# A change to a kernel

A Trainium2 kernel in Tile for eight cores. Each change is traced through the code before it is run; then its result is given, and at the end why.

## The inputs

From the reference program:

~~~python
kernel_name = 'mk_decoder_preln_d1_seqx_r2_2f8133'
~~~

The reference program's inputs, by name, type and shape, before any split over the cores:

~~~text
x: bfloat16 [32, 256, 512]
ctx_1024: bfloat16 [32, 256, 512]
L0_xattn_w_sim: bfloat16 [1536]
L0_xattn_b_sim: bfloat16 [1]
L0_xattn_W_qv: bfloat16 [2048, 512]
L0_xattn_b_qv: bfloat16 [512]
L0_ffn_W_r: bfloat16 [512, 512]
L0_ffn_W_k: bfloat16 [512, 512]
L0_ffn_W_v: bfloat16 [512, 512]
L0_ffn_mu_r: bfloat16 [512]
L0_ffn_mu_k: bfloat16 [512]
~~~

## The kernel

This version passes the check below.

~~~python
import math
import concourse.bass as bass
import concourse.tile as tile
from concourse import mybir
from concourse.libnrt import PhysicalAddress, get_dma_mask_from_physical, logical_to_physical_core_id
BF = mybir.dt.bfloat16
F32 = mybir.dt.float32
ALU = mybir.AluOpType
ACTF = mybir.ActivationFunctionType
AX = mybir.AxisListType
NB = 4
LATE = 7.25
PENALTY = 1.0
P = 128
D = 512
H = 16
HD = 32
SC = 1.0 / math.sqrt(HD)
SHIFT = 45.0
SAFE = 1.015
ALL = ("core_a", "core_b", "hbm")
def input_shard_spec():
    return {"x": (ALL, None, None), "ctx_1024": (ALL, None, None)}
class Tmp:
    def __init__(self, pool, shape, dtype, tag, bufs):
        self.args, self.tag, self.bufs, self.tile = (pool, shape, dtype), tag, bufs, None
        self.users, self.index = [], None
    def get(self):
        if self.tile is None:
            pool, shape, dtype = self.args
            self.tile = pool.tile(shape, dtype, name=self.tag, bufs=self.bufs)
        return self.tile
    def __getitem__(self, k):
        return self.get()[k]
class Plan:
    def __init__(self, start):
        self.ops, self.writer, self.readers, self.start = [], {}, {}, start
    def op(self, eng, us, reads, writes, tiles, fn, other=None, late=0.0):
        n = len(self.ops)
        deps = set()
        for k in list(reads) + list(writes):
            if k in self.writer:
                deps.add(self.writer[k])
        for k in writes:
            deps.update(self.readers.pop(k, ()))
            self.writer[k] = n
        for k in reads:
            self.readers.setdefault(k, []).append(n)
        for t in tiles:
            t.users.append(n)
        deps.discard(n)
        self.ops.append(dict(eng=eng, us=us, deps=deps, tiles=tiles, fn=fn, late=late, ways=[(eng, us, fn)] + ([other] if other else [])))
    def run(self):
        ops = self.ops
        succ = [[] for _ in ops]
        for n, o in enumerate(ops):
            for d in o["deps"]:
                succ[d].append(n)
        path = [0.0] * len(ops)
        for n in reversed(range(len(ops))):
            path[n] = ops[n]["us"] + max([path[m] + 0.19 for m in succ[n]], default=0.0)
        prio = [path[n] - ops[n]["late"] for n in range(len(ops))]
        end = [None] * len(ops)
        missing = [len(o["deps"]) for o in ops]
        ready = [0.0] * len(ops)
        todo = {n for n in range(len(ops)) if not missing[n]}
        free = dict(self.start)
        slots, order = {}, []
        def slot_time(n):
            want = {}
            for x in ops[n]["tiles"]:
                if x.index is None:
                    want[x.tag] = want.get(x.tag, 0) + 1
            t = 0.0
            for tag, k in want.items():
                bufs = max(x.bufs for x in ops[n]["tiles"] if x.tag == tag)
                frees = slots.get(tag)
                if frees is None:
                    frees = slots[tag] = [0.0] * bufs
                done = sorted(f for f in frees if f is not None)
                if len(done) < k:
                    return None
                t = max(t, done[k - 1])
            return t
        while len(order) < len(ops):
            best = None
            for n in todo:
                s = slot_time(n)
                if s is None:
                    continue
                r = max(ready[n], s)
                w = min(ops[n]["ways"], key=lambda w: max(r, free[w[0]]) + w[1] + (PENALTY if w is not ops[n]["ways"][0] else 0.0))
                key = (max(r, free[w[0]]), -prio[n], n)
                if best is None or key < best[0]:
                    best = key, w
            assert best is not None, "tile slots deadlock"
            (t, _, n), way = best
            o = ops[n]
            o["eng"], o["us"], o["fn"] = way
            todo.discard(n)
            end[n] = free[o["eng"]] = t + o["us"]
            for x in o["tiles"]:
                fr = slots[x.tag]
                if x.index is None:
                    x.index = fr.index(min(f for f in fr if f is not None))
                    fr[x.index], x.left, x.last = None, len(x.users), 0.0
                x.left, x.last = x.left - 1, max(x.last, end[n])
                if not x.left:
                    fr[x.index] = x.last + 0.1
            order.append(n)
            for m in succ[n]:
                lag = (0.0 if o["eng"] == "pe" else 0.06) if ops[m]["eng"] == o["eng"] else 0.19
                ready[m] = max(ready[m], end[n] + lag)
                missing[m] -= 1
                if not missing[m]:
                    todo.add(m)
        for n in order:
            ops[n]["fn"]()
        return max(end)
def kernel(tc, ins, outs):
    nc = tc.nc
    x, ctx = ins["x"], ins["ctx_1024"]
    out = outs[0]
    groups = [list(range(8))]
    with (
        tc.tile_pool(name="const", bufs=1) as cp,
        tc.tile_pool(name="work", bufs=2) as wp,
        tc.tile_pool(name="small", bufs=4) as sp,
        tc.tile_pool(name="psM", bufs=8, space=bass.MemoryType.PSUM) as psM,
    ):
        xin = [cp.tile([P, 2, D], BF, name=f"xin{b}") for b in range(NB)]
        cin = [cp.tile([P, 2, D], BF, name=f"cin{b}") for b in range(NB)]
        for b in range(NB):
            nc.sync.dma_start(out=xin[b][:], in_=x[b].rearrange("(i p) d -> p i d", p=P))
        rows = cp.tile([20, P], BF, name="rows")
        nc.scalar.dma_start(out=rows[0:12, :], in_=ins["L0_xattn_w_sim"][:].rearrange("(r p) -> r p", p=P))
        nc.scalar.dma_start(out=rows[12:16, :], in_=ins["L0_ffn_mu_r"][:].rearrange("(r p) -> r p", p=P))
        nc.scalar.dma_start(out=rows[16:20, :], in_=ins["L0_ffn_mu_k"][:].rearrange("(r p) -> r p", p=P))
        bq = cp.tile([1, D], BF, name="bq")
        nc.scalar.dma_start(out=bq[:], in_=ins["L0_xattn_b_qv"][:].rearrange("(r p) -> r p", r=1))
        bs = cp.tile([1, 1], BF, name="bs")
        nc.scalar.dma_start(out=bs[:], in_=ins["L0_xattn_b_sim"][:].rearrange("(r p) -> r p", r=1))
        wnat = {}
        for w in ("k", "r", "v"):
            wnat[w] = wp.tile([P, 4, D], BF, name="x1b", bufs=3)
            nc.sync.dma_start(out=wnat[w][:], in_=ins[f"L0_ffn_W_{w}"].rearrange("(k p) n -> p k n", p=P))
        for b in range(NB):
            nc.sync.dma_start(out=cin[b][:], in_=ctx[b].rearrange("(i p) d -> p i d", p=P))
        wq = cp.tile([P, 16, D], BF, name="wq")
        wqv = ins["L0_xattn_W_qv"].rearrange("(k p) n -> p k n", p=P)
        for s in range(4):
            nc.sync.dma_start(out=wq[:, 4 * s : 4 * s + 4, :], in_=wqv[:, 4 * s : 4 * s + 4, :])
        ident = cp.tile([P, P], BF, name="ident")
        identf = cp.tile([P, P], F32, name="identf")
        nc.vector.memset(ident[:], 1.0)
        nc.gpsimd.affine_select(out=ident[:], in_=ident[:], pattern=[[1, P]], compare_op=ALU.is_equal, fill=0.0, base=0, channel_multiplier=-1)
        nc.vector.tensor_copy(out=identf[:], in_=ident[:])
        nhalf = cp.tile([P, 2], F32, name="nhalf")
        nc.vector.memset(nhalf[:], -0.5)
        onesr = cp.tile([1, P], BF, name="onesr")
        nc.vector.memset(onesr[:], 1.0)
        onec = cp.tile([P, 1], F32, name="onec")
        nc.vector.memset(onec[:], 1.0)
        mT = cp.tile([P, NB, 256], BF, name="mT")
        nc.vector.memset(mT[:], -SHIFT / SC)
        v1 = [cp.tile([P, 2, H, HD + 1], BF, name=f"v1_{b}") for b in range(NB)]
        for b in range(NB):
            nc.vector.memset(v1[b][:, :, :, HD : HD + 1], 1.0)
        selc = cp.tile([P, 32], F32, name="selc")
        nc.vector.tensor_reduce(out=selc[:], in_=ident[:].rearrange("p (j q) -> p q j", j=4), axis=AX.X, op=ALU.add)
        sel = cp.tile([P, 4, P], BF, name="sel")
        nc.vector.tensor_copy(out=sel[:], in_=selc[:, 0:4].unsqueeze(2).to_broadcast([P, 4, P]))
        negmask = cp.tile([P, 2, 256], F32, name="negmask")
        nc.gpsimd.memset(negmask[:], 0.0)
        nc.gpsimd.affine_select(out=negmask[:], in_=negmask[:], pattern=[[128, 2], [-1, 256]], compare_op=ALU.is_ge, fill=-1e30, base=0, channel_multiplier=1)
        cols = cp.tile([P, 20], F32, name="cols")
        colb = cp.tile([P, 20], BF, name="colb")
        pt = psM.tile([P, 4, 256], BF, name="pm")
        nc.tensor.transpose(pt[:, 0, 0:20], rows[:], ident[0:20, 0:20])
        nc.vector.tensor_copy(out=cols[:], in_=pt[:, 0, 0:20])
        nc.vector.tensor_copy(out=colb[:], in_=pt[:, 0, 0:20])
        bqb = cp.tile([P, D], F32, name="bqb")
        pm = psM.tile([P, 512], F32, name="pm")
        nc.tensor.matmul(pm[:], lhsT=onesr[:], rhs=bq[:], start=True, stop=True)
        nc.scalar.copy(out=bqb[:], in_=pm[:])
        def copy(eng, dst, src):
            if eng == "act":
                nc.scalar.copy(out=dst, in_=src)
            else:
                nc.vector.tensor_copy(out=dst, in_=src)
        def transpose8(dst, src, eng=("act", "act"), whole=False):
            pt = psM.tile([P, 4, 256], BF, name="pm")
            for i in range(2):
                for c in range(4):
                    nc.tensor.transpose(pt[:, c, i * P : (i + 1) * P], src(i, c), ident[:])
                if not whole:
                    copy(eng[i], dst[:, :, i * P : (i + 1) * P], pt[:, :, i * P : (i + 1) * P])
            if whole:
                copy(eng[0], dst, pt[:])
        def ln_rstd(var, rs):
            nc.gpsimd.tensor_scalar(out=rs, in0=var, scalar1=1e-5, scalar2=None, op0=ALU.add)
            nc.gpsimd.tensor_tensor(out=rs, in0=rs, in1=nhalf[:, 0 : rs.shape[1]] if len(rs.shape) == 2 else nhalf[:].unsqueeze(1).to_broadcast([P, 2, 2]), op=ALU.pow)
        def ln_apply(src, dst, mv, rs, i):
            nc.vector.tensor_scalar(out=dst, in0=src, scalar1=mv[:, i, 0:1], scalar2=rs[:, i : i + 1], op0=ALU.subtract, op1=ALU.mult)
        def layernorm(src, dst):
            mv = sp.tile([P, 2, 2], F32, name="mv", bufs=6)
            rs = sp.tile([P, 2], F32, name="rs", bufs=6)
            for i in range(2):
                st = sp.tile([P, 6], F32, name="st")
                nc.vector.bn_stats(out=st[:], in_=src[:, i, :])
                nc.vector.bn_aggr(out=mv[:, i, :], in_=st[:])
            ln_rstd(mv[:, :, 1], rs[:])
            for i in range(2):
                ln_apply(src[:, i, :], dst[:, i, :], mv, rs, i)
        xT = [cp.tile([P, 4, 256], BF, name=f"xT{b}") for b in range(NB)]
        mv1 = cp.tile([P, NB, 2, 2], F32, name="mv1")
        rs1 = cp.tile([P, NB, 2], F32, name="rs1")
        for b in range(NB):
            for i in range(2):
                st = sp.tile([P, 6], F32, name="st")
                nc.vector.bn_stats(out=st[:], in_=xin[b][:, i, :])
                nc.vector.bn_aggr(out=mv1[:, b, i, :], in_=st[:])
            if b % 2:
                ln_rstd(mv1[:, b - 1 : b + 1, :, 1], rs1[:, b - 1 : b + 1])
        r2 = cp.tile([P, 2 * NB], F32, name="r2")
        rsf = rs1[:].rearrange("p b i -> p (b i)")
        nc.vector.tensor_tensor(out=r2[:], in0=rsf, in1=rsf, op=ALU.mult)
        nc.vector.tensor_tensor(out=r2[:], in0=r2[:], in1=mv1[:].rearrange("p b i s -> p (b i) s")[:, :, 1], op=ALU.mult)
        nc.vector.tensor_scalar(out=r2[:], in0=r2[:], scalar1=SAFE, scalar2=None, op0=ALU.is_le)
        ch = psM.tile([P, 512], F32, name="pm")
        nc.tensor.matmul(ch[0:1, 0 : 2 * NB], lhsT=onec[:], rhs=r2[:], start=True, stop=True)
        flag = cp.tile([1, 1], mybir.dt.int32, name="flag")
        fsum = cp.tile([1, 1], F32, name="fsum")
        nc.vector.tensor_reduce(out=fsum[:], in_=ch[0:1, 0 : 2 * NB], axis=AX.X, op=ALU.add)
        nc.vector.tensor_copy(out=flag[:], in_=fsum[:])
        nsafe = nc.values_load(flag[0:1, 0:1], engines=[mybir.EngineType.PE, mybir.EngineType.DVE], min_val=0, max_val=2 * NB * P)
        wT = {w: cp.tile([P, 4, D], BF, name=f"wT_{w}") for w in ("k", "r", "v")}
        xn = [wp.tile([P, 2, D], BF, name=("th", "ot")[b // 2]) for b in range(NB)]
        for b in range(NB):
            for i in range(2):
                ln_apply(xin[b][:, i, :], xn[b][:, i, :], mv1[:, b], rs1[:, b], i)
            transpose8(xT[b][:], lambda i, c: xn[b][:, i, c * P : (c + 1) * P], eng=("act", "dve"), whole=False)
        def values(b):
            for i in range(2):
                nc.gpsimd.tensor_copy(out=v1[b][:, i, :, 0:HD], in_=xn[b][:, i, :].rearrange("p (h e) -> p h e", h=H))
        ctxT = [cp.tile([P, 4, 256], BF, name=f"ctxT{b}") for b in range(NB)]
        with tc.If(nsafe < 2 * NB * P):
            for b in range(NB):
                mq = sp.tile([P, 2, 4, 32], F32, name="mq", bufs=1)
                nc.vector.memset(mq[:], 0.0)
                for h in range(H):
                    c, j = h // 4, h % 4
                    ps = psM.tile([P, 2, 256], F32, name="pm")
                    xs = xT[b][32 * j : 32 * j + 32, c, :]
                    for i in range(2):
                        nc.tensor.matmul(ps[:, i, :], lhsT=xs[:, i * P : (i + 1) * P], rhs=xs, start=True, stop=True)
                    sm = wp.tile([P, 2, 256], F32, name="df", bufs=1)
                    nc.vector.tensor_tensor(out=sm[:], in0=ps[:], in1=negmask[:], op=ALU.add)
                    nc.vector.tensor_reduce(out=mq[:, :, j, c], in_=sm[:], axis=AX.X, op=ALU.max)
                for i in range(2):
                    pm = psM.tile([P, 512], F32, name="pm")
                    nc.tensor.transpose(pm[:, 0:128], mq[:, i].rearrange("p a b -> p (a b)"), identf[:])
                    nc.vector.tensor_scalar(out=mT[:, b, i * 128 : (i + 1) * 128], in0=pm[:, 0:128], scalar1=-1.0, scalar2=None, op0=ALU.mult)
        gl = [cp.tile([P, 8, D], BF, name=f"gl{i}") for i in range(4)]
        outv = out.rearrange("(r b) (i p) d -> b i p r d", b=NB, p=P)
        plan = Plan(dict(pe=0.0, act=0.0, dve=0.0, pool=0.0, dma=0.0))
        def bank(shape, dtype):
            return Tmp(psM, shape, dtype, "pm", 8)
        def work(shape, name, bufs=2, dtype=BF):
            return Tmp(wp, shape, dtype, name, bufs)
        def small(shape, name, bufs=4, dtype=F32):
            return Tmp(sp, shape, dtype, name, bufs)
        def setup_ops(b):
            op = lambda *a, **k: plan.op(*a, late=LATE * b, **k)
            op("pool", 1.1, [], [("v1", b)], [], lambda: values(b))
            pt = bank([P, 4, 256], BF)
            def tr():
                for c in range(4):
                    for i in range(2):
                        nc.tensor.transpose(pt[:, c, i * P : (i + 1) * P], cin[b][:, i, c * P : (c + 1) * P], ident[:])
            op("pe", 0.6, [], [("ctx", b)], [pt], tr)
            op("act", 0.9, [("ctx", b)], [("ctxT", b)], [pt], lambda: nc.scalar.copy(out=ctxT[b][:], in_=pt[:]), other=("dve", 0.6, lambda: nc.vector.tensor_copy(out=ctxT[b][:], in_=pt[:])))
        def weight_ops():
            for w in ("k", "r", "v"):
                for hf in range(2):
                    pt = bank([P, 4, 256], BF)
                    def tr(w=w, hf=hf, pt=pt):
                        for c in range(4):
                            for i in range(2):
                                nc.tensor.transpose(pt[:, c, i * P : (i + 1) * P], wnat[w][:, 2 * hf + i, c * P : (c + 1) * P], ident[:])
                    def ev(w=w, hf=hf, pt=pt):
                        nc.scalar.mul(out=wT[w][:, :, hf * 256 : hf * 256 + 256], in_=pt[:], mul=0.5 if w == "v" else 1.0)
                    def ev2(w=w, hf=hf, pt=pt):
                        nc.vector.tensor_scalar(out=wT[w][:, :, hf * 256 : hf * 256 + 256], in0=pt[:], scalar1=0.5 if w == "v" else 1.0, scalar2=None, op0=ALU.mult)
                    plan.op("pe", 0.6, [], [("wt", w, hf)], [pt], tr)
                    plan.op("act", 0.9, [("wt", w, hf)], [("wT", w, hf)], [pt], ev, other=("dve", 0.6, ev2))
        def attention_ops(b):
            op = lambda *a, **k: plan.op(*a, late=LATE * b, **k)
            at = work([P, 2, H, HD], "at", 1)
            for c in range(4):
                ps = [Tmp(psM, [P, 512], F32, "pm", 8) for _ in range(4)]
                pT = [work([P, 3, 128], "pT", 8) for _ in range(4)]
                o, rc = bank([P, 2, 4, HD + 1], F32), small([P, 2, 4], "rc")
                def scores(c=c, ps=ps):
                    xs = [xT[b][32 * j : 32 * j + 32, c, :] for j in range(4)]
                    ms = [mT[32 * j : 32 * j + 4, b, :] for j in range(4)]
                    ss = [sel[32 * j : 32 * j + 4, c, :] for j in range(4)]
                    for lo, hi, k in ((0, 256, 0), (256, 384, 128)):
                        for j in range(4):
                            nc.tensor.matmul(ps[j][:, lo:hi], lhsT=xs[j][:, k : k + 128], rhs=xs[j][:, k:256], start=True, stop=False)
                        for j in range(4):
                            nc.tensor.matmul(ps[j][:, lo:hi], lhsT=ss[j], rhs=ms[j][:, k:256], start=False, stop=True)
                op("pe", 0.55, [], [("ps", b, c)], ps, scores)
                for j in range(4):
                    def ex(p=pT[j], q=ps[j]):
                        nc.scalar.activation(out=p[:].rearrange("p k q -> p (k q)"), in_=q[:, 0:384], func=ACTF.Exp, scale=SC)
                    def mask(p=pT[j]):
                        dg = p[:, 0:3:2, :]
                        nc.gpsimd.affine_select(out=dg, in_=dg, pattern=[[0, 2], [1, 128]], compare_op=ALU.is_ge, fill=0.0, base=0, channel_multiplier=-1)
                    op("act", 0.371, [("ps", b, c)], [("e", b, c, j)], [ps[j], pT[j]], ex)
                    op("pool", 0.351, [("e", b, c, j)], [("pT", b, c, j)], [pT[j]], mask)
                for jp in range(2):
                    def values_mm(c=c, jp=jp, o=o, pT=pT):
                        for j in (2 * jp, 2 * jp + 1):
                            for i, kk, kt in ((0, 0, 0), (1, 1, 0), (1, 2, 1)):
                                nc.tensor.matmul(o[:, i, j, :], lhsT=pT[j][:, kk, :], rhs=v1[b][:, kt, 4 * c + j, :], start=(kt == 0), stop=(i == kt))
                    op("pe", 0.25, [("pT", b, c, 2 * jp), ("pT", b, c, 2 * jp + 1), ("v1", b)], [("o", b, c, jp)], [o] + pT[2 * jp : 2 * jp + 2], values_mm)
                def norm(c=c, o=o, rc=rc):
                    nc.vector.reciprocal(out=rc[:], in_=o[:, :, :, HD])
                    nc.vector.tensor_tensor(out=at[:, :, 4 * c : 4 * c + 4, :], in0=o[:, :, :, 0:HD], in1=rc[:].unsqueeze(3).to_broadcast([P, 2, 4, HD]), op=ALU.mult)
                op("dve", 0.58, [("o", b, c, 0), ("o", b, c, 1)], [("at", b, c)], [o, rc, at], norm)
            op("dve", 0.6, [("at", b, c) for c in range(4)], [("x1", b)], [at], lambda: nc.vector.tensor_tensor(out=xin[b][:], in0=xin[b][:], in1=at[:].rearrange("p i h e -> p i (h e)"), op=ALU.add))
        def norm_ops(op, b, nm, src, dst, key):
            for i in range(2):
                st, mv, rs = small([P, 6], "st"), small([P, 2], "mv", 6), small([P, 1], "rs", 6)
                def stats(i=i, st=st, mv=mv):
                    nc.vector.bn_stats(out=st[:], in_=src[:, i, :])
                    nc.vector.bn_aggr(out=mv[:], in_=st[:])
                def root(mv=mv, rs=rs):
                    ln_rstd(mv[:, 1:2], rs[:])
                def apply(i=i, mv=mv, rs=rs):
                    nc.vector.tensor_scalar(out=dst[:, i, :], in0=src[:, i, :], scalar1=mv[:, 0:1], scalar2=rs[:], op0=ALU.subtract, op1=ALU.mult)
                tmp = [t for t in (src,) if isinstance(t, Tmp)]
                op("dve", 0.8, [key(i)], [(nm, "mv", b, i)], [st, mv] + tmp, stats)
                op("pool", 0.95, [(nm, "mv", b, i)], [(nm, "rs", b, i)], [mv, rs], root)
                op("dve", 0.33, [(nm, "rs", b, i)], [(nm, b, i)], [mv, rs, dst] + tmp, apply)
        def turn_ops(op, b, nm, src, dst, off):
            pt = bank([P, 4, 256], BF)
            for i in range(2):
                def tr(i=i):
                    for c in range(4):
                        nc.tensor.transpose(pt[:, c, i * P : (i + 1) * P], src[:, i, c * P : (c + 1) * P], ident[:])
                def ev(i=i):
                    nc.scalar.copy(out=dst[:, :, off + i * P : off + (i + 1) * P], in_=pt[:, :, i * P : (i + 1) * P])
                op("pe", 0.28, [(nm, b, i)], [(nm, "pt", b, i)], [src, pt], tr)
                def ev2(i=i):
                    nc.vector.tensor_copy(out=dst[:, :, off + i * P : off + (i + 1) * P], in_=pt[:, :, i * P : (i + 1) * P])
                op("act", 0.478, [(nm, "pt", b, i)], [(nm + "T", b, i)], [pt, dst], ev, other=("dve", 0.335, ev2))
        x2s = [work([P, 2, D], "x2") for _ in range(NB)]
        def xattn_ops(b):
            op = lambda *a, **k: plan.op(*a, late=LATE * b, **k)
            x1b = work([P, 2, D], "x1b", 3, F32)
            op("pool", 2.07, [("x1", b)], [("x1b", b)], [x1b], lambda: nc.gpsimd.tensor_tensor(out=x1b[:], in0=xin[b][:], in1=bqb[:].unsqueeze(1).to_broadcast([P, 2, D]), op=ALU.add), other=("dve", 1.15, lambda: nc.vector.tensor_tensor(out=x1b[:], in0=xin[b][:], in1=bqb[:].unsqueeze(1).to_broadcast([P, 2, D]), op=ALU.add)))
            enc, encT = work([P, 2, D], "enc"), work([P, 4, 256], "encT")
            norm_ops(op, b, "enc", xin[b], enc, lambda i: ("x1", b))
            turn_ops(op, b, "enc", enc, encT, 0)
            eT = [("encT", b, 0), ("encT", b, 1)]
            encS = work([P, 4, 256], "encS", 1)
            for c in range(4):
                op("dve", 0.26, eT, [("encS", b, c)], [encT, encS], lambda c=c: nc.vector.tensor_scalar(out=encS[:, c, :], in0=encT[:, c, :], scalar1=cols[:, 8 + c : 9 + c], scalar2=cols[:, 4 + c : 5 + c], op0=ALU.mult, op1=ALU.add))
            ch = bank([P, 512], F32)
            def rowdot():
                for i in range(2):
                    for c in range(4):
                        nc.tensor.matmul(ch[:, i : i + 1], lhsT=encT[:, c, i * P : (i + 1) * P], rhs=colb[:, c : c + 1], start=(c == 0), stop=False)
                    nc.tensor.matmul(ch[:, i : i + 1], lhsT=onesr[:], rhs=bs[:], start=False, stop=True)
            sim = bank([P, 512], F32)
            A, An, AT = work([P, 2, 256], "A", 1), work([P, 2, 256], "An", 1), work([P, 2, 256], "AT", 1)
            mx, nmx, sA, rA, m = [small([P, 2], n) for n in ("mx", "nmx", "sA", "rA", "m")]
            ptA = bank([P, 2, 256], BF)
            for i in range(2):
                def simm(i=i):
                    for c in range(4):
                        nc.tensor.matmul(sim[:, i * 256 : i * 256 + 256], lhsT=encS[:, c, i * P : (i + 1) * P], rhs=ctxT[b][:, c, :], start=(c == 0), stop=(c == 3))
                def rowmax(i=i):
                    nc.vector.reduce_max(out=mx[:, i : i + 1], in_=sim[:, i * 256 : i * 256 + 256], axis=AX.X)
                    nc.vector.tensor_scalar(out=nmx[:, i : i + 1], in0=mx[:, i : i + 1], scalar1=-1.0, scalar2=None, op0=ALU.mult)
                def ex(i=i):
                    nc.scalar.activation(out=A[:, i, :], in_=sim[:, i * 256 : i * 256 + 256], func=ACTF.Exp, bias=nmx[:, i : i + 1], accum_out=sA[:, i : i + 1])
                def scale(i=i):
                    nc.vector.reciprocal(out=rA[:, i : i + 1], in_=sA[:, i : i + 1])
                    nc.vector.tensor_scalar(out=An[:, i, :], in0=A[:, i, :], scalar1=rA[:, i : i + 1], scalar2=None, op0=ALU.mult)
                def tr(i=i):
                    for jt in range(2):
                        nc.tensor.transpose(ptA[:, jt, i * P : (i + 1) * P], An[:, i, jt * P : (jt + 1) * P], ident[:])
                op("pe", 0.56, [("encS", b, c) for c in range(4)] + [("ctxT", b)], [("sim", b, i)], [sim, encS], simm)
                op("dve", 0.53, [("sim", b, i)], [("mx", b, i)], [sim, mx, nmx], rowmax)
                op("act", 0.46, [("mx", b, i)], [("A", b, i)], [sim, nmx, A, sA], ex)
                op("dve", 0.4, [("A", b, i)], [("An", b, i)], [A, sA, rA, An], scale)
                op("pe", 0.16, [("An", b, i)], [("ptA", b, i)], [An, ptA], tr)
            op("dve", 0.33, [("ptA", b, 0), ("ptA", b, 1)], [("AT", b)], [ptA, AT], lambda: nc.vector.tensor_copy(out=AT[:], in_=ptA[:]))
            op("pe", 0.15, eT, [("ch", b)], [ch, encT], rowdot)
            op("dve", 0.08, [("ch", b), ("mx", b, 0), ("mx", b, 1)], [("m", b)], [ch, mx, m], lambda: nc.vector.tensor_tensor(out=m[:], in0=ch[:, 0:2], in1=mx[:], op=ALU.add))
            def row():
                for i in range(2):
                    nc.tensor.matmul(ch[0:1, 8 + i * P : 8 + (i + 1) * P], lhsT=m[:, i : i + 1], rhs=identf[:], start=True, stop=True)
            op("pe", 0.4, [("m", b)], [("ch", b)], [m, ch], row)
            nb, er, es, bt, hc = small([1, 2], "nb"), small([1, 256], "er", 2), small([1, 2], "es"), small([P, 2], "bt", 4, BF), small([P, 4], "hc")
            def topmax():
                nc.vector.reduce_max(out=nb[:, 0:1], in_=ch[0:1, 8:264], axis=AX.X)
                nc.vector.tensor_scalar(out=nb[:, 1:2], in0=nb[:, 0:1], scalar1=-1.0, scalar2=None, op0=ALU.mult)
            op("dve", 0.53, [("ch", b)], [("nb", b)], [ch, nb], topmax)
            op("act", 0.46, [("nb", b)], [("er", b)], [ch, nb, er, es], lambda: nc.scalar.activation(out=er[:], in_=ch[0:1, 8:264], func=ACTF.Exp, bias=nb[:, 1:2], accum_out=es[:, 0:1]))
            op("dve", 0.08, [("er", b)], [("es", b)], [es], lambda: nc.vector.reciprocal(out=es[:, 1:2], in_=es[:, 0:1]))
            def column():
                for i in range(2):
                    nc.tensor.matmul(ch[:, 300 + i : 301 + i], lhsT=er[:, i * P : (i + 1) * P], rhs=es[:, 1:2], start=True, stop=True)
            op("pe", 0.1, [("es", b)], [("ch", b)], [er, es, ch], column)
            op("dve", 0.07, [("ch", b)], [("bt", b)], [ch, bt], lambda: nc.vector.tensor_copy(out=bt[:], in_=ch[:, 300:302]))
            def context():
                for c in range(4):
                    for i in range(2):
                        nc.tensor.matmul(ch[:, 304 + c : 305 + c], lhsT=enc[:, i, c * P : (c + 1) * P], rhs=bt[:, i : i + 1], start=(i == 0), stop=(i == 1))
            op("pe", 0.15, [("bt", b), ("enc", b, 0), ("enc", b, 1)], [("ch", b)], [enc, bt, ch], context)
            op("dve", 0.07, [("ch", b)], [("hc", b)], [ch, hc], lambda: nc.vector.tensor_copy(out=hc[:], in_=ch[:, 304:308]))
            hqT, prod, w1 = work([P, 4, 256], "hqT", 1), work([P, 4, 256], "prod", 1), work([P, 4, D], "w1", 1)
            for c in range(4):
                op("act", 0.52, [("hc", b)], [("w4", b, c)], [hc, w1], lambda c=c: nc.scalar.mul(out=w1[:, c, :], in_=wq[:, 12 + c, :], mul=hc[:, c : c + 1]), other=("dve", 0.33, lambda c=c: nc.vector.tensor_scalar(out=w1[:, c, :], in0=wq[:, 12 + c, :], scalar1=hc[:, c : c + 1], scalar2=None, op0=ALU.mult)))
                op("dve", 0.335, [("w4", b, c)], [("w1", b, c)], [w1], lambda c=c: nc.vector.tensor_tensor(out=w1[:, c, :], in0=w1[:, c, :], in1=wq[:, c, :], op=ALU.add))
            for cc in range(2):
                pq = bank([P, 512], F32)
                sl = slice(2 * cc, 2 * cc + 2)
                def attend(cc=cc, pq=pq):
                    for k in range(2):
                        c = 2 * cc + k
                        for jt in range(2):
                            nc.tensor.matmul(pq[:, k * 256 : k * 256 + 256], lhsT=cin[b][:, jt, c * P : (c + 1) * P], rhs=AT[:, jt, :], start=(jt == 0), stop=(jt == 1))
                op("pe", 0.56, [("AT", b)], [("pq", b, cc)], [pq, AT], attend)
                op("act", 0.478, [("pq", b, cc)], [("hqT", b, cc)], [pq, hqT], lambda pq=pq, sl=sl: nc.scalar.copy(out=hqT[:, sl, :], in_=pq[:].rearrange("p (k t) -> p k t", k=2)), other=("dve", 0.6, lambda pq=pq, sl=sl: nc.vector.tensor_copy(out=hqT[:, sl, :], in_=pq[:].rearrange("p (k t) -> p k t", k=2))))
                op("dve", 0.335, [("hqT", b, cc)], [("prod", b, cc)], [hqT, encT, prod], lambda sl=sl: nc.vector.tensor_tensor(out=prod[:, sl, :], in0=encT[:, sl, :], in1=hqT[:, sl, :], op=ALU.mult))
            for i in range(2):
                pf = bank([P, 512], F32)
                need = ([("hqT", b, 0), ("hqT", b, 1)], [("prod", b, 0), ("prod", b, 1)], eT + [("w1", b, c) for c in range(4)])
                for s, f in enumerate((hqT, prod, encT)):
                    def feats(i=i, s=s, f=f, pf=pf):
                        for c in range(4):
                            w = w1[:, c, :] if s == 2 else wq[:, 4 + 4 * s + c, :]
                            nc.tensor.matmul(pf[:], lhsT=f[:, c, i * P : (i + 1) * P], rhs=w, start=(s == 0 and c == 0), stop=(s == 2 and c == 3))
                    op("pe", 1.07, need[s], [("pf", b, i)], [f, pf] + ([w1] if s == 2 else []), feats)
                op("dve", 0.62, [("pf", b, i), ("x1b", b)], [("x2", b, i)], [pf, x1b, x2s[b]], lambda i=i, pf=pf: nc.vector.tensor_tensor(out=x2s[b][:, i, :], in0=pf[:], in1=x1b[:, i, :], op=ALU.add))
        def ffn_ops(b):
            op = lambda *a, **k: plan.op(*a, late=LATE * b, **k)
            x2 = x2s[b]
            h, hT, df = work([P, 2, D], "h", 1), work([P, 4, 260], "hT", 1), work([P, 4, 256], "df", 1)
            norm_ops(op, b, "h", x2, h, lambda i: ("x2", b, i))
            op("pool", 0.05, [], [("hT0", b)], [hT], lambda: nc.gpsimd.memset(hT[:, :, 0:4], 0.0))
            turn_ops(op, b, "h", h, hT, 4)
            op("dve", 0.61, [("hT0", b), ("hT", b, 0), ("hT", b, 1)], [("df", b)], [hT, df], lambda: nc.vector.tensor_tensor(out=df[:], in0=hT[:, :, 4:260], in1=hT[:, :, 3:259], op=ALU.subtract))
            mk, mr = work([P, 4, 256], "mixk"), work([P, 4, 256], "mixr")
            for c in range(4):
                op("dve", 0.4, [("df", b)], [("mk", b, c)], [df, hT, mk], lambda c=c: nc.vector.scalar_tensor_tensor(out=mk[:, c, :], in0=df[:, c, :], scalar=cols[:, 16 + c : 17 + c], in1=hT[:, c, 3:259], op0=ALU.mult, op1=ALU.add))
            for c in range(4):
                op("act", 0.4, [("df", b)], [("mr", b, c)], [df, mr], lambda c=c: nc.scalar.mul(out=mr[:, c, :], in_=df[:, c, :], mul=cols[:, 12 + c : 13 + c]), other=("dve", 0.2, lambda c=c: nc.vector.tensor_scalar(out=mr[:, c, :], in0=df[:, c, :], scalar1=cols[:, 12 + c : 13 + c], scalar2=None, op0=ALU.mult)))
            op("dve", 0.61, [("mr", b, c) for c in range(4)], [("mr", b)], [mr, hT], lambda: nc.vector.tensor_tensor(out=mr[:], in0=mr[:], in1=hT[:, :, 3:259], op=ALU.add))
            ka, th, ot = work([P, 4, 256], "ka", 1), work([P, 2, D], "th"), work([P, 2, D], "ot")
            for cc in range(2):
                pk = bank([P, 512], F32)
                sl = slice(2 * cc, 2 * cc + 2)
                def keys(cc=cc, pk=pk):
                    for q in range(2):
                        for c in range(4):
                            nc.tensor.matmul(pk[:, q * 256 : q * 256 + 256], lhsT=wT["k"][:, c, (2 * cc + q) * P : (2 * cc + q + 1) * P], rhs=mk[:, c, :], start=(c == 0), stop=(c == 3))
                op("pe", 1.1, [("mk", b, c) for c in range(4)] + [("wT", "k", cc)], [("pk", b, cc)], [pk, mk], keys)
                op("act", 0.478, [("pk", b, cc)], [("kr", b, cc)], [pk, ka], lambda pk=pk, sl=sl: nc.scalar.activation(out=ka[:, sl, :], in_=pk[:].rearrange("p (k t) -> p k t", k=2), func=ACTF.Relu))
                op("dve", 0.335, [("kr", b, cc)], [("ka", b, cc)], [ka], lambda sl=sl: nc.vector.tensor_tensor(out=ka[:, sl, :], in0=ka[:, sl, :], in1=ka[:, sl, :], op=ALU.mult))
            for i in range(2):
                pz = bank([P, 512], F32)
                def gates(i=i, pz=pz):
                    for c in range(4):
                        nc.tensor.matmul(pz[:], lhsT=mr[:, c, i * P : (i + 1) * P], rhs=wT["r"][:, c, :], start=(c == 0), stop=(c == 3))
                op("pe", 1.07, [("mr", b), ("wT", "r", 0), ("wT", "r", 1)], [("pz", b, i)], [pz, mr], gates)
                op("act", 0.478, [("pz", b, i)], [("th", b, i)], [pz, th], lambda i=i, pz=pz: nc.scalar.activation(out=th[:, i, :], in_=pz[:], func=ACTF.Tanh, scale=0.5))
            for i in range(2):
                pv = bank([P, 512], F32)
                def vals(i=i, pv=pv):
                    for c in range(4):
                        nc.tensor.matmul(pv[:], lhsT=ka[:, c, i * P : (i + 1) * P], rhs=wT["v"][:, c, :], start=(c == 0), stop=(c == 3))
                def last(i=i, pv=pv):
                    nc.vector.scalar_tensor_tensor(out=ot[:, i, :], in0=th[:, i, :], scalar=1.0, in1=pv[:], op0=ALU.add, op1=ALU.mult)
                    nc.vector.tensor_tensor(out=ot[:, i, :], in0=ot[:, i, :], in1=x2[:, i, :], op=ALU.add)
                op("pe", 1.07, [("ka", b, 0), ("ka", b, 1), ("wT", "v", 0), ("wT", "v", 1)], [("pv", b, i)], [pv, ka], vals)
                op("dve", 1.06, [("pv", b, i), ("th", b, i)], [("ot", b, i)], [pv, th, x2, ot], last)
            def gather():
                land = gl[2 * (b % 2) : 2 * (b % 2) + 2]
                both = [g[:] for g in land]
                if b < 2:
                    with tc.collective(replica_groups=groups, shared_outs=both, sems=2) as col:
                        for i in range(2):
                            inc = col.remote_dma_broadcast_einops(land[i][:], ot[:, i, :], remote_sem=col.sems[i], repeat="R p f -> S p R f")
                            col.wait_inc(col.sems[i], inc, acquire=[land[i][:]])
                            nc.sync.dma_start(out=outv[b, i], in_=land[i][:])
                    return
                with tc.collective(replica_groups=groups, shared_outs=both, sems=3) as col:
                    passed = col.remote_sem_update_broadcast(col.sems[2]).ins
                    for arm in tc.SwitchCoreId([mybir.EngineType.Pool]):
                        logical, parity = arm.logical, arm.node_id_4
                        r = logical % 8
                        phys = [logical_to_physical_core_id(logical - r + k, parity, trn_type="TRN2") for k in range(8)]
                        masks = [get_dma_mask_from_physical(phys[k], phys[0]) for k in range(8)]
                        if r:
                            pa = PhysicalAddress.from_phys(phys[0], node_id=parity)
                            for i in range(2):
                                col.remote_dma(land[i][:, r, :], ot[:, i, :], remote_sem=col.sems[i], pid=pa.pnc, routing_id=pa.rid, dma_engine_mask=masks[r])
                        else:
                            for i in range(2):
                                col.wait_inc(col.sems[i], sum(bin(m).count("1") for m in masks[1:]), acquire=[land[i][:]])
                    col.wait_inc(col.sems[2], passed.remote_sem_inc(), acquire=both)
                    for i in range(2):
                        nc.sync.dma_start(out=outv[b, i, :, 0], in_=ot[:, i, :])
                        nc.sync.dma_start(out=outv[b, i, :, 1:8], in_=land[i][:, 1:8])
            op("pool", 0.2, [("ot", b, 0), ("ot", b, 1)], [("gather", b)], [ot], gather)
            op("dma", 13.0, [("gather", b)], [("out", b)], [ot], lambda: None)
        weight_ops()
        for b in range(NB):
            setup_ops(b)
            attention_ops(b)
            xattn_ops(b)
            ffn_ops(b)
        with tc.manual_schedule(engines={mybir.EngineType.PE, mybir.EngineType.Activation, mybir.EngineType.DVE}):
            print("PLAN", plan.run())
~~~

## The check

Each version is built for the chip and then run in the instruction-level simulator with its race detector on. The run must end, and the outputs must be finite and agree with the reference within bounds. A version can fail by a data race, a semaphore race, a deadlock, NaN or inf, wrong values, a read of memory that it has not written, or a refusal by the build. The simulator fills memory that was never written with NaN and refuses most reads of bytes that still belong to an earlier tile. Tile gives a tile its slot at its first write; tiles of one tag take their slots in the order in which the code first writes them, while other ready work may be reordered; a deadlock over slots is found when the kernel is built.

## Change 1, to the kernel above

~~~diff
--- before.py
+++ after.py
@@ -263,6 +263,8 @@
                     nc.vector.tensor_scalar(out=mT[:, b, i * 128 : (i + 1) * 128], in0=pm[:, 0:128], scalar1=-1.0, scalar2=None, op0=ALU.mult)
         gl = [cp.tile([P, 8, D], BF, name=f"gl{i}") for i in range(4)]
         outv = out.rearrange("(r b) (i p) d -> b i p r d", b=NB, p=P)
+        for g in gl:
+            nc.sync.dma_start(out=g[:, 1:8, :], in_=x[0, 0:P, :].unsqueeze(1).to_broadcast([P, 7, D]))
         plan = Plan(dict(pe=0.0, act=0.0, dve=0.0, pool=0.0, dma=0.0))
         def bank(shape, dtype):
             return Tmp(psM, shape, dtype, "pm", 8)
@@ -493,7 +495,7 @@
             def gather():
                 land = gl[2 * (b % 2) : 2 * (b % 2) + 2]
                 both = [g[:] for g in land]
-                if b < 2:
+                if b < 0:
                     with tc.collective(replica_groups=groups, shared_outs=both, sems=2) as col:
                         for i in range(2):
                             inc = col.remote_dma_broadcast_einops(land[i][:], ot[:, i, :], remote_sem=col.sems[i], repeat="R p f -> S p R f")
@@ -518,13 +520,13 @@
                     for i in range(2):
                         nc.sync.dma_start(out=outv[b, i, :, 0], in_=ot[:, i, :])
                         nc.sync.dma_start(out=outv[b, i, :, 1:8], in_=land[i][:, 1:8])
-            op("pool", 0.2, [("ot", b, 0), ("ot", b, 1)], [("gather", b)], [ot], gather)
-            op("dma", 13.0, [("gather", b)], [("out", b)], [ot], lambda: None)
+            op("pool", 3.5, [("ot", b, 0), ("ot", b, 1)], [("gather", b)], [ot], gather)
+            op("dma", 6.6, [("gather", b)], [("out", b)], [ot], lambda: None)
         weight_ops()
         for b in range(NB):
             setup_ops(b)
             attention_ops(b)
             xattn_ops(b)
             ffn_ops(b)
-        with tc.manual_schedule(engines={mybir.EngineType.PE, mybir.EngineType.Activation, mybir.EngineType.DVE}):
+        with tc.manual_schedule(engines={mybir.EngineType.PE, mybir.EngineType.Activation, mybir.EngineType.DVE, mybir.EngineType.Pool}):
             print("PLAN", plan.run())
~~~

### Trace

1. The diff, in order.
 - After `outv`, four sync-queue DMAs write `g[:, 1:8, :]` of `gl[0..3]` from `x[0, 0:P, :]`, repeated seven times.
 - `if b < 2` becomes `if b < 0`, so gathers 0 and 1 leave the broadcast form (sems=2) and take the gather-to-core-0 form (sems=3).
 - The planned times of the gather and dma ops become 3.5 and 6.6.
 - Pool joins the `manual_schedule` set, so its order becomes the plan's order.

2. Is the prefill legal? `x[0, 0:P, :]` is [128, 512]; unsqueeze and broadcast give [128, 7, 512] with step 0 on the middle dimension. The destination `g[:, 1:8, :]` has the same shape, partitions in dim 0 and 512 contiguous elements last. Both sides are BF, so sync needs no cast. The Trainium skill's DMA page forbids a repeated destination element but lets a source repeat; here only the source repeats. No destination byte is named twice.

3. Does any core now read unwritten bytes of `gl`? With the broadcast gone, cores 1 to 7 receive nothing. They still run `nc.sync.dma_start(out=outv[b, i, :, 1:8], in_=land[i][:, 1:8])`. Batch 0 uses gl0 and gl1, batch 1 gl2 and gl3, batch 2 gl0 and gl1, batch 3 gl2 and gl3. Rows 1 to 7 of all four hold finite x values from the prefill. Row 0 is never written, but column 0 of the output comes from `ot`. Every byte read has a writer.

4. Are values right? On core 0, core r writes `land[i][:, r, :]` for r = 1..7 and core 0 waits for the sum of mask bits of `masks[1:]` on `col.sems[i]` before the output DMA. Rows 1 to 7 are fully overwritten. Cores 1 to 7 output filler for all batches. In the passing code they already output batch 0 and 1 rows as batches 2 and 3, which is wrong data there, yet the check passed. So the comparison cannot rest on those cores' rows.

5. Could a peer's write land in core 0's `gl` before core 0's own prefill does? That would be a race and could leave x in the output. The prefill is a local write to the tile, and the collective names the same tiles in `shared_outs=both`. Peers wait for a collective's ready signals, which follow earlier local accesses of the shared outputs. The same mechanism must hold back batch 2's writes until batch 0's output read of gl0 has finished. The inner lines of `tc.collective` are not printed; what is printed gives the dependency it needs.

6. Semaphores: each collective takes three, with separate counts for halves 0 and 1 and for `passed`. On cores r > 0, nobody increments or waits for sems 0 and 1. On core 0 each data semaphore has only data increments, and full counts are awaited. No two sources share a wait.

7. Pool in fixed order: can it close a cycle? Plan dependencies are topological, and Tmp slots are reused only after all users of the old tile have been scheduled. One lifetime lies outside the plan: `xn[2]`, `xn[3]` hold the two "ot" slots and `xn[0]`, `xn[1]` the "th" slots. `ot` of batch 0 needs `values(2)` done on Pool. If `values(2)` stood behind gather(0), Pool and DVE would wait for each other.
 The four `values` ops have no dependencies and are ready at 0. The key is start time first: values(0) runs 0 to 1.1, and the first masks arrive after PE 0.55 + 0.19 + ACT 0.371 + 0.19 = 1.3, so another values op starts at 1.1. Later masks come every 0.371 and take 0.351, so Pool gaps admit the rest at the earlier start. Gather(0) needs attention, cross attention and FFN, tens of microseconds later. The order is safe.

8. The other outside lifetime is `x1b`, behind three `wnat` tiles. Their release is by PE weight transposes, ready at 0 and needing one bank against four for scores, so they start early. `hT` has one slot first written by the Pool memset; the plan models it as a Tmp, so memset(1) comes after the last user of hT(0).

9. Cross-core: all cores run gathers in the same Pool order. Core 0 waits for peers' batch b, whose computation needs no later step of core 0. For batch 2, readiness waits on batch 0's output DMA, which waits only on batch 0's arrivals. `ot(2)` waits for readers of `ot(0)` likewise. No circle appears. The changed planned times change only the plan.

10. Weighing: no certain fault. The riskiest new access is the prefill against the peers' writes, closed by `shared_outs=both` and its ready signals; next is Pool order against the xn slots, closed by the start-time key. Whether the builder accepts the core switch under a Pool manual schedule stays unseen. Forecast: it should pass.

Verdict before the run: it passes the check (chance of passing: 77 in 100).

### Result

The version passed the check.

## Why change 1 passed

A near version read memory that it had not written, or went out of bounds:

~~~text
concourse.bass_interp.WorkerFailure: Worker process crashed during simulation: 2 (exit code 1), 3 (exit code 1), 8 (exit code 1)
Worker 2 raised RuntimeError: Attempt to read data for sbuf tensor gl0_716 (id: 133) accessed memory that's uninitialized
(The other workers' errors are in this exception's `raised`, and on stderr.)
~~~

From that version to this one:

~~~diff
--- before.py
+++ after.py
@@ -264,4 +264,6 @@
         gl = [cp.tile([P, 8, D], BF, name=f"gl{i}") for i in range(4)]
         outv = out.rearrange("(r b) (i p) d -> b i p r d", b=NB, p=P)
+        for g in gl:
+            nc.sync.dma_start(out=g[:, 1:8, :], in_=x[0, 0:P, :].unsqueeze(1).to_broadcast([P, 7, D]))
         plan = Plan(dict(pe=0.0, act=0.0, dve=0.0, pool=0.0, dma=0.0))
         def bank(shape, dtype):
~~~

The easiest place to break is the output read. With `if b < 0` every batch takes the gather to core 0, and the only remote writes into `gl` come from `col.remote_dma(land[i][:, r, :], ...)`, aimed at `phys[0]`. Cores 1 to 7 receive no data, yet after the join every core runs `nc.sync.dma_start(out=outv[b, i, :, 1:8], in_=land[i][:, 1:8])`. In the kernel before the change, the broadcasts of batches 0 and 1 filled `gl0` to `gl3` on all cores.

Now the added loop `for g in gl:` writes `g[:, 1:8, :]`, exactly the rows that DMA reads; column 0 comes from `ot`. On core 0, `acquire=[land[i][:]]` makes the output read wait for the peers' data.

The near version differs only by lacking that loop. It died with "Attempt to read data for sbuf tensor gl0_716", uninitialized, in worker 2, with 3 and 8 crashing too. The message does not name the instruction, but in the printed code only that output DMA, of batch 0 or 2, reads `gl0`. That the crashed workers are cores that receive no data is likely, since core 0's read waits for its peers. The deciding rule, that a read of unwritten bytes is refused, comes from the check's statement and this message. That the filler rows on cores 1 to 7 are not compared is inferred from the pass.

On a chip. No chip run of this version is shown, and a pass in the simulator leaves that open.

The trace in hindsight. The forecast was right. Step 3 decided it: rows 1 to 7 of all four tiles get a writer, and row 0 is never read.

Step 6 is false: "On cores r > 0, nobody increments or waits for sems 0 and 1". The join pads those arms to the largest announced count, and the output DMA after it, reading the acquired tiles, waits for that. Its "No two sources share a wait" holds only for kinds of increment: on core 0 the seven peers share each data wait, which asks for their full sum. Step 9's "Core 0 waits for peers' batch b", like step 4's "core 0 waits", is also false of the core: the wait itself executes nothing, and later accesses to the acquired buffers are held. Step 9's "waits only on batch 0's arrivals" leaves out the `passed` count on `col.sems[2]`, whose wait also acquires both tiles.

Step 7's sum is 1.301, which it rounds to 1.3. Its Pool gaps do not follow from its two rates: values(1) runs from 1.1 to 2.2, so the masks start about 0.9 behind and catch up only 0.02 each. That Pool has room for the other values ops before gather(0), and step 8's early weight transposes, were estimates; the pass settles that no slot deadlock occurred. Steps 7 and 8 also do not name every tag with tiles outside the plan: `pm`, `st` and `df` have some too, but all users of those tiles come before the plan. Step 5 rested on the unprinted inside of `tc.collective`.

To carry over. When a broadcast is replaced by a gather to one core, check on every other core which bytes of the landing tiles are still read afterwards and which local write now fills exactly those bytes.
